# A change to a kernel

A Trainium2 kernel in Tile. Each change is traced through the code before it is run; then its result is given, and at the end why.

## The inputs

From the reference program:

~~~python
kernel_name = 'mk_gnn_preln_d1_gnn_r8_719f78'
~~~

The reference program's inputs, by name, type and shape:

~~~text
x: float32 [12500, 128]
src: int32 [212500]
dst: int32 [212500]
edge_attr_128: float32 [212500, 128]
edge_weight1: float32 [212500, 1]
L0_gnn_Wq: float32 [128, 128]
L0_gnn_bq: float32 [128]
L0_gnn_Wk: float32 [128, 128]
L0_gnn_bk: float32 [128]
L0_gnn_Wv: float32 [128, 128]
L0_gnn_bv: float32 [128]
L0_gnn_Wo: float32 [128, 128]
L0_gnn_bo: float32 [128]
L0_gnn_lam: float32 []
~~~

## The kernel

This version passes the check below. Parts that the changes do not touch are left out, as marked.

~~~python
from contextlib import ExitStack
import concourse.bass as bass
import concourse.tile as tile
from concourse import mybir
from concourse._compat import with_exitstack
F32 = mybir.dt.float32
BF = mybir.dt.bfloat16
I32 = mybir.dt.int32
AF = mybir.ActivationFunctionType
ALU = mybir.AluOpType
AX = mybir.AxisListType
PSUM = bass.MemoryType.PSUM
# ... lines 13 to 20 left out
def general_path(ctx: ExitStack, tc: tile.TileContext, x, src, dst, edge_attr,
                              edge_weight, Wq, bq, Wk, bk, Wv, bv, Wo, bo, lam, out):
    nc = tc.nc
    N, F = x.shape
    E = src.shape[0]
    P = 128
    NH = -(-N // P)
# ... lines 28 to 32 left out
    B = 4
# ... lines 34 to 40 left out
    consts = ctx.enter_context(tc.tile_pool(name="consts", bufs=1))
# ... lines 42 to 52 left out
    nc.vector.tensor_scalar(ident_hi, ident, float(P), None, op0=ALU.mult)
    earlier = consts.tile([P, P], F32, name="earlier")
    nc.vector.tensor_scalar(earlier, jp, 0.0, None, op0=ALU.is_lt)
    later = consts.tile([P, P], F32, name="later")
    nc.vector.tensor_scalar(later, jp, 0.0, None, op0=ALU.is_gt)
    slots = consts.tile([P, P], BF, name="slots")
    nc.gpsimd.iota(slots, pattern=[[1, P]], base=0, channel_multiplier=0,
                   allow_small_or_imprecise_dtypes=True)
# ... lines 61 to 67 left out
    end = consts.tile([P, NH], F32, name="end")
# ... lines 69 to 87 left out
    with tc.tile_pool(name="wload", bufs=2) as wload, \
            tc.tile_pool(name="wps", bufs=2, space=PSUM) as wps:
# ... lines 90 to 105 left out
    with tc.tile_pool(name="prep", bufs=1) as prep:
# ... lines 107 to 135 left out
    with tc.tile_pool(name="node", bufs=2) as node, \
            tc.tile_pool(name="node_ps", bufs=2, space=PSUM) as node_ps, \
            tc.tile_pool(name="hist", bufs=4) as hist, \
            tc.tile_pool(name="hist_ps", bufs=1, space=PSUM) as hist_ps:
# ... lines 140 to 175 left out
        nc.tensor.matmul(before_ps, later, upto[:, NH - 1:NH], start=True, stop=True)
        before = hist.tile([P, 1], F32, name="before", bufs=1)
        nc.vector.tensor_copy(before, before_ps)
        nc.vector.tensor_scalar(end, upto, before, None, op0=ALU.add)
        nc.vector.tensor_sub(start, end, degree)
    def to_rows(pool, at, shape, name):
        p = shape[0]
        a = pool.tile([P] + shape[1:], I32, name=name + "_a")
        b = pool.tile([P] + shape[1:], I32, name=name + "_b")
        c = pool.tile([P] + shape[1:], I32, name=name + "_c")
# ... lines 186 to 192 left out
    with tc.tile_pool(name="work", bufs=3) as work, \
            tc.tile_pool(name="tables", bufs=3) as tables, \
            tc.tile_pool(name="edge_ps", bufs=1, space=PSUM) as edge_ps:
        whole = edge_attr[:J * P, :].rearrange("(p j) f -> p j f", p=P)
        table = start
        for j, nb, p in groups:
            ea = work.tile([P, B, F], F32, name="ea", bufs=4)
# ... lines 200 to 203 left out
            qq = work.tile([P, B, 2, F], F32, name="qq", bufs=4)
# ... lines 205 to 209 left out
            oh_lo, oh_hi = one_hots(work, j, nb, p)
# ... lines 211 to 221 left out
            loT = work.tile([P, B, P], F32, name="loT", bufs=2)
# ... lines 223 to 225 left out
            at = work.tile([P, 2, B], F32, name="at")
            for b in range(nb):
# ... lines 228 to 230 left out
                same = work.tile([P, P], F32, name="same", bufs=2)
# ... lines 232 to 235 left out
            for b in range(nb):
                own = work.tile([P, NH], F32, name="own", bufs=2)
# ... lines 238 to 240 left out
            place = work.tile([P, B], I32, name="place")
            nc.vector.tensor_add(place[:p, :nb], at[:p, 0, :nb], at[:p, 1, :nb])
            row = to_rows(work, place[:p, :nb], [p, nb], "row")
            eT_ps = edge_ps.tile([P, B, P], F32, name="eT_ps", bufs=2)
            for b in range(nb):
                nc.tensor.transpose(eT_ps[:, b, :p], ea[:p, b, :], ident[:p, :p])
            eT = work.tile([P, B, P], F32, name="eT", bufs=2)
            nc.scalar.copy(eT[:, :nb, :p], eT_ps[:, :nb, :p])
            k_ps = edge_ps.tile([P, B, F], F32, name="k_ps", bufs=2)
            nc.tensor.matmul(k_ps[:p, :nb, :], ones[:, :p], bk_row[:, :nb, :], start=True, stop=False)
            for b in range(nb):
                nc.tensor.matmul(k_ps[:p, b, :], eT[:, b, :p], wk, start=False, stop=(b == nb - 1))
            prod = work.tile([P, B, 3, F], F32, name="prod", bufs=2)
# ... lines 254 to 256 left out
            line = work.tile([P, B, R], F32, name="line")
# ... lines 258 to 274 left out
    with tc.tile_pool(name="scan", bufs=2) as scan, \
            tc.tile_pool(name="scan_ps", bufs=2, space=PSUM) as scan_ps, \
            tc.tile_pool(name="back_ps", bufs=2, space=PSUM) as back_ps:
# ... lines 278 to 338 left out
    with tc.tile_pool(name="ends", bufs=1) as ends, \
            tc.tile_pool(name="fin", bufs=2) as fin, \
            tc.tile_pool(name="fin_ps", bufs=2, space=PSUM) as fin_ps:
# ... lines 342 to 344 left out
        some = ends.tile([P, NH], F32, name="some")
        nc.vector.tensor_scalar(some, degree, 0.0, None, op0=ALU.is_gt)
        for g in range(4):
# ... lines 348 to 350 left out
            nc.vector.tensor_scalar(e_g, end, float((g + 1) * Q), None, op0=ALU.min)
# ... lines 352 to 420 left out
def ordered_path(ctx: ExitStack, tc: tile.TileContext, flag, x, src, dst, edge_attr, edge_weight,
                 Wq, bq, Wk, bk, Wv, bv, Wo, bo, lam, out):
    nc = tc.nc
    N, F = x.shape
    E = src.shape[0]
    P = 128
    NI = -(-N // P)
    NP = P * NI
    BE, JN = 512, 4
    NB = -(-E // BE)
    S = 5
    T = (NB + S - 1) // S
    G = T - 1
    RB = 4
    RW = NB // RB
    RC = RB * BE
    EL = E - (NB - 1) * BE
    assert S * G + 1 == NB and NB % RB == 0 and EL % JN == 0
    W = 38
    K3 = 3 * W
    H3 = 3 * HEADS
    R = S * H3
    HEAD = 64
    NU, CU = NI // 2, 7
    CH = 2 * CU
    UN = 2 * P
    LAST = N // 2 - (NU - 1) * P
    assert NI % 2 == 0 and NU % CU == 0 and N % 2 == 0 and 96 <= LAST < P
    START, RATE, NEAR = round(G * BE * N / E), BE * N // E, 90
    PACE, CLOSE = BE * N / E, 60
    def parts_of(u):
        return [s for s in range(S)
                if (s == 0 or START * s - NEAR < UN * (u + 1))
                and (s == S - 1 or UN * u <= START * (s + 1) + NEAR)]
    def stored_at(u):
        of = parts_of(u)
        t = -(-(UN * (u + 1) + NEAR - START * of[0]) // RATE)
        return t + 2 if len(of) == 1 and t < T else None
    dram = ctx.enter_context(tc.tile_pool(name="dram", bufs=1, space=DRAM))
    q_table = dram.tile([NP, F], F32, name="q_table")
    q3_table = dram.tile([3 * NP, F], BF, name="q3_table")
    rel_d = dram.tile([NB, BE], BF, name="rel_d")
    base_d = dram.tile([NB], I32, name="base_d")
    far_d = dram.tile([NB * BE + JN], BF, name="far_d")
    sums = [dram.tile([NP, 2, 2 * H3], F32, name=f"sums{i}") for i in range(S)]
    consts = ctx.enter_context(tc.tile_pool(name="consts", bufs=1))
    jp = consts.tile([P, P], I32, name="jp")
    nc.gpsimd.iota(jp, pattern=[[1, P]], base=0, channel_multiplier=-1)
    ident = consts.tile([P, P], F32, name="ident")
    nc.vector.tensor_scalar(ident, jp, 0.0, None, op0=ALU.is_equal)
    third = consts.tile([P, 1], F32, name="third")
    threes = consts.tile([P, W], F32, name="threes")
    nc.gpsimd.iota(threes, pattern=[[3, W]], base=0, channel_multiplier=-1,
                   allow_small_or_imprecise_dtypes=True)
    blocks = consts.tile([RW, RB], F32, name="blocks")
    nc.gpsimd.iota(blocks, pattern=[[1, RB]], base=0, channel_multiplier=RB,
                   allow_small_or_imprecise_dtypes=True)
    nc.vector.tensor_scalar(threes, threes, 0.0, None, op0=ALU.is_le)
    nc.vector.tensor_reduce(third, threes, AX.X, ALU.add)
    before = consts.tile([P, 1], F32, name="before")
    nc.vector.tensor_scalar(before, third, -1.0, None, op0=ALU.mult)
    ones3 = consts.tile([3, P], BF, name="ones3")
    nc.vector.memset(ones3, 1.0)
    eps = consts.tile([P, 1], F32, name="eps")
    nc.vector.memset(eps, EPS)
    wq, wv, wk, wo = [consts.tile([P, F], F32, name=n) for n in ("wq", "wv", "wk", "wo")]
    b3 = consts.tile([3, 3, F], BF, name="b3")
    bv3, bk3, bo3 = [b3[:, i, None, :].to_broadcast([3, JN, F]) for i in range(3)]
    bq_all = consts.tile([P, F], F32, name="bq_all")
    inv = consts.tile([P, NI], F32, name="inv")
    shift = consts.tile([P, NI], F32, name="shift")
    blank = jp.bitcast(F32)[:, :2 * 2 * H3]
    src_i = consts.tile([P, NB, JN], I32, name="src_i")
    att_t = consts.tile([P, NB, JN], F32, name="att_t")
    K4 = 1 + S * JN
    shows = consts.tile([K4, JN, S, W], BF, name="shows")
    ends_t = [consts.tile([K4, P], BF, name=f"ends_t{i}") for i in range(2)]
    for to in ends_t:
        nc.vector.memset(to[0:1, :], 1.0)
    bases = consts.tile([1, NB], I32, name="bases")
    marks = consts.tile([RW, 4, RB], F32, name="marks")
# ... lines 502 to 508 stand in the diff
    load = edges.enter_context(tc.tile_pool(name="load", bufs=2))
    pinned = {}
    def pin(inst):
        engine = str(inst.ins.engine)
        if engine in pinned:
            tc.add_manual_dep(inst.ins, pinned[engine], mybir.DependencyInfo(
                mybir.DependencyClass.NoSync, mybir.DependencyReason.DATA), reason="in order")
        pinned[engine] = inst.ins.name
        return inst
    def rows_in(to, t, q):
        top, cut = (RW - 1) * RC, 96
        pin(q.dma_start(to[0:cut, :], t[:cut * RC].rearrange("(r c) -> r c", c=RC)))
        pin(q.dma_start(to[cut:RW - 1, :], t[cut * RC:top].rearrange("(r c) -> r c", c=RC)))
        pin(q.dma_start(to[RW - 1:RW, :E - top], t[None, top:E]))
    qqs, st, eas, behind, base_v, places = {}, {}, {}, {}, {}, {}
    def block_rows(t):
        lo = t if t < G else t - 1
        return lo, slice(0, S * G) if t < G else slice(1, S * G + 1)
    def fetch(t):
        if t >= T:
            return
        far = load.tile([R, BE + 1], BF, name="far", bufs=4)
        lo = t * BE
        of = bass.AP(far_d.tensor, far_d.offset + lo, [[G * BE, S], [0, H3], [1, BE + 1]])
        pin(nc.sync.dma_start(far, of))
        _, base_v[t] = nc.values_load_multi_w_load_instructions(
            bases[0:1, t:t + (S - 1) * G + 1:G], engines=[mybir.EngineType.SP], min_val=0, max_val=N - 1,
            skip_runtime_bounds_check_because="the indices of nodes are below N")
        st[t] = dict(far=far)
    def fetch_places(t):
        if t >= G:
            return
        at, part = block_rows(t)
        relb = places[t] = load.tile([P, S, BE], BF, name="relb")
        pin(nc.sync.dma_start(relb, rel_d[part].rearrange("(s b) e -> s b e", b=G)
                              [None, :, at, :].to_broadcast([P, S, BE])))
    def fetch_rows(t, of=range(S)):
        if t >= G:
            return
        if 0 in of:
            st[t]["win"] = load.tile([K3, S, F], BF, name="win")
        for s in of:
            win = pin(nc.sync.dma_start(st[t]["win"][:, s, :],
                                        q3_table[bass.ds(base_v[t][s] * 3, K3), :]))
            apart(win, [term_stores[u] for u in units_of(s, t)])
    def units_of(s, t):
        at = PACE * (s * G + t)
        lo, hi = at - CLOSE, at + CLOSE + W
        return range(max(0, int(lo // UN)), min(NU - 1, int(hi // UN)) + 1)
    term_stores = {}
    def apart(inst, keep=()):
        tc.declare_no_dep(inst.ins, group="terms", keep=keep,
                          reason="rows of other nodes, as checked")
        tc.add_to_no_dep_group("terms", inst.ins)
    def put_terms(u, q3):
        put = pin(nc.sync.dma_start(
            q3_table[3 * u * UN:3 * (u + 1) * UN, :].rearrange("(p k) f -> p (k f)", k=6),
            q3.rearrange("p k t f -> p (k t f)")))
        apart(put)
        term_stores[u] = put.ins
    due_at = {}
    for t in range(G):
        for s in range(S):
            for u in units_of(s, t):
                due_at.setdefault(u, t)
    first_units = [u for u in sorted(due_at, key=lambda u: (due_at[u], u)) if due_at[u] < 5]
    other_units = [u for u in sorted(due_at, key=lambda u: (due_at[u], u)) if due_at[u] >= 5]
    def fetch_edges(t):
        if t < G:
            ea = eas[t] = load.tile([P, S, JN * F], F32, name="ea")
            pin(nc.sync.dma_start(
                ea, edge_attr[:end * BE, :].rearrange("(s b p j) f -> p s b (j f)", s=S, b=G, p=P)
                [:, :, t, :]))
    def gather(g, of=range(JN)):
        if g < end:
            if 0 in of:
                qqs[g] = gath.tile([P, JN, F], F32, name="qq")
            qq = qqs[g]
            s, t = g % S, g // S
            for j in of:
# ... lines 589 to 596 left out
                if (g - LOOK, j) in behind:
                    tc.add_manual_dep(rows.ins, behind[g - LOOK, j], mybir.DependencyInfo(
# ... lines 599 to 601 left out
    def fetch_few():
        few["i"] = consts.tile([EL, 2], I32, name="few_i")
        for i, t in enumerate((src, dst)):
            pin(nc.sync.dma_start(few["i"][:, i:i + 1], t[end * BE:, None]))
    def gather_few():
        rows = gath.tile([P, JN, F], F32, name="qq")[:EL]
        few["q"], few["ea"] = rows[:, 0:2, :], rows[:, 2, :]
        pin(nc.sync.dma_start(few["ea"], edge_attr[end * BE:, :]))
# ... lines 610 to 623 left out
    with tc.tile_pool(name="prep", bufs=1) as prep, \
            tc.tile_pool(name="node", bufs=2) as node, \
            tc.tile_pool(name="prep_ps", bufs=2, space=PSUM) as prep_ps, \
            tc.tile_pool(name="node_ps", bufs=3, space=PSUM) as node_ps:
# ... lines 628 to 681 left out
        def turn_edges(of, to, which=range(RB)):
# ... lines 683 to 690 left out
            return prep.tile([P, RC], BF, name="of", bufs=2)[:RW]
# ... lines 692 to 826 left out
        for g in range(-2, GN + max(RAW, len(new) + 1)):
# ... lines 828 to 839 left out
            if g == 16:
                fetch_edges(0)
                fetch_few()
            r = g - GN
            if r == -1:
                for b in range(RAW, LOOK):
# ... lines 846 to 876 left out
    class Nodes:
# ... lines 878 to 883 left out
            for i, u in enumerate(self.of):
                unit_in(self.x[:, 2 * i:2 * i + 2, :], u)
        def load_sums(self, to=None, more=None):
            self.ab = fin.tile([P, JN, 2, 2 * H3], F32, name="ab", bufs=3) if to is None else to
            for i, u in enumerate(self.of):
                both = slice(2 * i, 2 * i + 2)
                of = parts_of(u)
                def rows(s):
                    return (sums[s][u * UN:(u + 1) * UN].rearrange("(p k) i c -> p k (i c)", p=P))
                pin(nc.sync.dma_start(self.ab[:, both].rearrange("p k i c -> p k (i c)"), rows(of[0])))
                if len(of) > 1:
                    pin(nc.scalar.dma_start(more[:, both].rearrange("p k i c -> p k (i c)"), rows(of[1])))
        def normalize(self, lo, hi):
            if lo == 0 and self.h is None:
                self.h = fin.tile([P, JN, F], F32, name="h", bufs=4)
            for b in range(lo, min(hi, self.n)):
                n = 2 * self.of[b // 2] + b % 2
                pin(nc.scalar.activation(self.h[:, b, :], self.x[:, b, :], AF.Relu,
                                         bias=shift[:, n:n + 1], scale=inv[:, n:n + 1]))
        def scores(self):
            n = self.n
            score = self.score = fin.tile([P, JN, HEADS], F32, name="score")
            scores_of(self.ab[:, :n], score[:, :n])
        def turn(self, to):
            for b in range(self.n):
                pin(nc.tensor.transpose(to[:, b, :], self.h[:, b, :], ident))
            if self.hT is None:
                self.hT = fin.tile([P, JN, P], F32, name="hT")
            pin(nc.scalar.copy(self.hT[:, :self.n], to[:, :self.n]))
        def product(self, to, bias, w):
            pin(nc.tensor.matmul(to[:, :self.n, :], ones3, bias[:, :self.n, :], start=True, stop=False))
            for b in range(self.n):
                pin(nc.tensor.matmul(to[:, b, :], self.hT[:, b, :], w, start=False,
                                     stop=(b == self.n - 1)))
        def project_v(self, to):
            self.held = to
            self.product(to, bv3, wv)
        def weigh(self, to):
            pin(nc.vector.tensor_mul(
                self.h[:, :self.n, :].rearrange("p n (h d) -> p (n h) d", d=DIM),
                to[:, :self.n, :].rearrange("p n (h d) -> p (n h) d", d=DIM),
                self.score[:, :self.n, :].rearrange("p n h -> p (n h)")[:, :, None]
                .to_broadcast([P, self.n * HEADS, DIM])))
        def project_o(self, to):
            n = self.n
            self.product(to, bo3, wo)
            o = self.h[:, :n]
            self.held = to
            pin(nc.scalar.activation(o, to[:, :n], AF.Copy, scale=SLOPE))
        def add_x(self, engine):
            n, to = self.n, self.held
            o, y = self.h[:, :n], self.x[:, :n]
            pin(nc.vector.tensor_max(o, o, to[:, :n]))
            pin(engine.tensor_add(y, o, y))
        def store(self):
            for i, u in enumerate(self.of):
                y = self.x[:, 2 * i:2 * i + 2, :].rearrange("p k f -> p (k f)")
                if u < NU - 1:
                    pin(nc.sync.dma_start(units(out, u, 1, F)[:, 0, :], y))
                else:
                    pin(nc.sync.dma_start(out[u * UN:, :].rearrange("(p k) f -> p (k f)", k=2),
                                          y[:LAST, :]))
    pairs, todo = {}, sorted((stored_at(u), u) for u in range(NU) if stored_at(u) is not None)
    for t in range(0, T - 1, 2):
        if len(todo) > 1 and todo[1][0] <= t:
            pairs[t] = Nodes([todo.pop(0)[1], todo.pop(0)[1]])
    rest = [u for _, u in todo] + [u for u in range(NU) if stored_at(u) is None]
    rest = [Nodes(rest[i:i + 2]) for i in range(0, len(rest), 2)]
    with tc.tile_pool(name="work", bufs=2) as work, \
            tc.tile_pool(name="scan", bufs=2) as scan, \
            tc.tile_pool(name="ps", bufs=1, space=PSUM) as ps:
        kqs, eTs, qds, ohs, lTs, prods = {}, {}, {}, {}, {}, {}
        def bank(g, i):
            if g not in kqs:
                kqs[g] = ps.tile([P, 2, JN, F], F32, name="kq_ps", bufs=2)
            return kqs[g][:, i]
        def one_hots(g):
            if g < end:
                oh = ohs[g] = work.tile([K3, BE], BF, name="oh", bufs=5)
                d = places[g // S][:K3, g % S, :]
# ... lines 964 to 973 stand in the diff
            k_ps = bank(g, 0)
            pin(nc.tensor.matmul(k_ps, ones3, bk3, start=True, stop=False))
            for j in range(JN):
                pin(nc.tensor.matmul(k_ps[:, j, :], eTs[g][:, j, :], wk, start=False,
                                     stop=(j == JN - 1)))
            del eTs[g]
        def spread_q(g):
            s, d = g % S, st[g // S]
            qd_ps = bank(g, 1)
# ... lines 983 to 989 stand in the diff
            s, t = g % S, g // S
            if s == 0:
                lTs[t] = scan.tile([P, JN, S, H3], F32, name="lT", bufs=3)
            if s % 2 == 0:
                prods[0] = work.tile([P, JN, 2, 3, F], F32, name="prod", bufs=1)
            prod = prods[0][:, :, s % 2]
            pin(nc.vector.tensor_mul(prod[:, :, 2, :], qds[g], kqs[g][:, 0]))
            pin(nc.vector.tensor_mul(prod[:, :, 0:2, :],
                                     qqs[g][:, :, None, :].to_broadcast([P, JN, 2, F]),
                                     kqs[g].rearrange("p i j f -> p j i f")))
            if s % 2 == 1 or s == S - 1:
                lo = s - s % 2
                pin(nc.vector.tensor_reduce(
                    lTs[t][:, :, lo:s + 1, :].rearrange("p j s c -> p j (s c)"),
                    prods[0][:, :, :s + 1 - lo].rearrange("p j s i (h d) -> p j (s i h) d", d=DIM),
                    AX.X, ALU.add))
            del kqs[g], qds[g], qqs[g]
        last = {}
        ends_ab = scan.tile([P, len(rest) * JN, 2, 2 * H3], F32, name="ends_ab", bufs=1)
        for i in range(2):
# ... lines 1010 to 1016 stand in the diff
            l_ps = small([R, P, JN], "l_ps")
            for j in range(JN):
                pin(nc.tensor.transpose(l_ps[:, :, j], lTs[t][:, j].rearrange("p s c -> p (s c)"),
                                        ident))
            st[t]["l"] = l_ps.rearrange("r p j -> r (p j)")
            if t == 0:
                l_few = scan.tile([R, HEAD], F32, name="l_few", bufs=1)
                pin(nc.scalar.copy(l_few, st[t]["l"][:, :HEAD]))
                pin(nc.sync.dma_start(l_end[:R - H3, :], l_few[H3:, :]))
        def logits_few():
            eT_ps = small([P, EL], "few_ps")
            pin(nc.tensor.transpose(eT_ps, few["ea"], ident[:EL, :EL]))
            eT = scan.tile([P, EL], F32, name="few_eT", bufs=1)
            pin(nc.scalar.copy(eT, eT_ps))
            k_ps = small([EL, F], "few_ps")
            pin(nc.tensor.matmul(k_ps, ones3[:, :EL], b3[:, 1, :], start=True, stop=False))
            pin(nc.tensor.matmul(k_ps, eT, wk, start=False, stop=True))
            prod = scan.tile([EL, 3, F], F32, name="few_prod", bufs=1)
            for i in range(2):
                pin(nc.vector.tensor_mul(prod[:, 2 * i, :], few["q"][:, i, :], k_ps))
            pin(nc.vector.tensor_mul(prod[:, 1, :], few["q"][:, 0, :], few["q"][:, 1, :]))
            l = scan.tile([EL, H3], F32, name="few_l", bufs=1)
            pin(nc.vector.tensor_reduce(l, prod.rearrange("p i (h d) -> p (i h) d", d=DIM), AX.X,
                                        ALU.add))
            l_ps = small([H3, EL], "few_ps")
            pin(nc.tensor.transpose(l_ps, l, ident[:EL, :EL]))
            lT = scan.tile([H3, EL], F32, name="few_lT", bufs=1)
            pin(nc.scalar.copy(lT, l_ps))
            pin(nc.sync.dma_start(l_end[R - H3:, :EL], lT))
        def scan_on(t):
            d = st[t]
            n = BE if t < G else HEAD
            u = d["u"] = scan.tile([R, BE], F32, name="u", bufs=2)
            pin(nc.vector.tensor_tensor_scan(u[:, :n], d["far"][:, :n], d["l"] if t < G else l_end,
                                             last.get("u", -FAR), op0=ALU.add, op1=ALU.max))
            last["u"] = u[:, BE - 1:]
            if t > 0:
                head = st[t - 1]["head"] = scan.tile([R, HEAD], F32, name="head")
                pin(nc.vector.tensor_tensor_scan(head[:, ::-1], d["far"][:, HEAD:0:-1],
                                                 u[:, HEAD - 1::-1], -FAR, op0=ALU.add, op1=ALU.max))
        def spread_far(t):
            far_ps = st[t]["far_ps"] = small([R, BE], "far_ps")
            pin(nc.scalar.copy(far_ps, st[t]["far"][:, 1:]))
        def scan_back(t):
            d = st[t]
            if t < G:
                m = d["m"] = scan.tile([R, BE], F32, name="m")
                far = d["far"][:, BE:0:-1] if "far_ps" not in d else d["far_ps"][:, ::-1]
                pin(nc.vector.tensor_tensor_scan(m[:, ::-1], far, d["u"][:, ::-1],
                                                 d["head"][:, 0:1], op0=ALU.add, op1=ALU.max))
            else:
                head = st[t - 1]["head"]
                m = d["m"] = scan.tile([R, HEAD], F32, name="m_end", bufs=1)
                pin(nc.vector.tensor_sub(m, head, l_end))
        held = {}
        def other_terms(t, s):
            if s == 0 and other_units and due_at[other_units[0]] <= t + 5:
                held["u"] = other_units.pop(0)
            if not held:
                return
            u = held["u"]
            if s == 0:
                held["q"] = work.tile([P, 2, F], F32, name="more_q", bufs=1)
                pin(nc.sync.dma_start(held["q"].rearrange("p k f -> p (k f)"),
                                      units(q_table, u, 1, F)[:, 0, :]))
            elif s == 2:
                q3 = held["q3"] = work.tile([P, 2, 3, F], BF, name="more_q3", bufs=1)
                pin(nc.scalar.copy(q3[:, :, 0, :], held["q"]))
                pin(nc.vector.tensor_sub(held["q"], held["q"], q3[:, :, 0, :]))
            elif s == 3:
                pin(nc.scalar.copy(held["q3"][:, :, 1, :], held["q"]))
                pin(nc.vector.tensor_sub(held["q3"][:, :, 2, :], held["q"], held["q3"][:, :, 1, :]))
                put_terms(u, held["q3"])
                held.clear()
        def examine():
            n = 5
            seen = scan.tile([RW, n, RB], F32, name="seen", bufs=1)
            base, top, first, prev = [marks[:, i] for i in range(4)]
            pin(nc.vector.tensor_sub(seen[:, 0], top, base))
            pin(nc.vector.tensor_scalar(seen[:, 0], seen[:, 0], float(W) - 0.5, None, op0=ALU.is_gt))
# ... lines 1097 to 1104 left out
            some = scan.tile([RW, 1], F32, name="some", bufs=1)
            pin(nc.vector.tensor_reduce(some, seen.rearrange("r i a -> r (i a)"), AX.X, ALU.max))
            some_ps = small([1, RW], "some_ps")
# ... lines 1108 to 1123 left out
        def turn_max(t):
            d = st[t]
            n, width = (P, BE) if t < G else (HEAD // JN, HEAD)
            m_ps = d["mT"] = small([P, JN, R], "m_ps")
            for j in range(JN):
                pin(nc.tensor.transpose(m_ps[:n, j, :], d["m"][:, j:width:JN], ident[:R, :R]))
        def powers(t):
            d = st[t]
            back = d["back"] = work.tile([P, JN, S, 2, H3], F32, name="back")
# ... lines 1133 to 1153 left out
        def show_ends(t):
            sel = st[t]["sel"] = work.tile([P, JN, S, W], F32, name="sel", bufs=3)
            for i in range(0, JN, 2):
                d = small([P, 2, S, W], "d_ps")
# ... lines 1158 to 1163 left out
        def to_rows(t):
            d = st[t]
            n = P if t < G else HEAD // JN
            w_ps = small([3 * W, 2, 3, 2 * H3], "w_ps")
            for i, (lo, _) in enumerate(trios):
                for j in range(JN):
                    pin(nc.tensor.matmul(w_ps[:, i].rearrange("p s c -> p (s c)"),
                                         d["sel"][:n, j, lo:lo + 3, :].rearrange("p s w -> p (s w)"),
                                         d["back"][:n, j, lo:lo + 3].rearrange("p s i c -> p (s i c)"),
                                         start=(i == 0 and j == 0), stop=(i == 1 and j == JN - 1)))
            rows = work.tile([3 * W, 2, 3, 2 * H3], F32, name="rows")
            pin(nc.scalar.copy(rows, w_ps))
            d["rows"] = rows
        def put_rows(t, of=range(S)):
            for i, (lo, own) in enumerate(trios):
                for k in own:
                    s = lo + k
                    if s not in of:
                        continue
                    first = 1 if t == 0 and s > 0 else 0
                    upto = 1 if t == T - 1 and s < S - 1 else W
                    pin(nc.sync.dma_start(
                        sums[s][first:NP][bass.ds(base_v[t][s], upto - first), t % 2, :],
                        st[t]["rows"][k * W + first:k * W + upto, i, k, :]))
            if S - 1 in of:
                del st[t], base_v[t]
        def later(f, t, *more):
            if 0 <= t < T:
                f(t, *more)
        def nodes_before(t, s):
            new, old = pairs.get(t - t % 2), pairs.get(t - t % 2 - 2)
            if new and t % 2 == 1 and s == 4:
                new.project_v(small([P, JN, F], "node_ps"))
            if old and t % 2 == 0 and s == 4:
                old.project_o(small([P, JN, F], "node_ps"))
        def nodes_between(t, s):
            new, old = pairs.get(t - t % 2), pairs.get(t - t % 2 - 2)
            even = t % 2 == 0
            if new and even and s == 0:
                new.load_x()
            if new and even and s == 2:
                new.normalize(0, 2)
            if new and even and s == 3:
                new.load_sums()
                new.normalize(2, 4)
            if new and not even and s == 0:
                new.scores()
            if new and not even and s == 1:
                new.turn(small([P, JN, P], "node_ps"))
            if new and not even and s == 4:
                new.weigh(new.held)
            if old and even and s == (1 if t < T else 2):
                old.turn(small([P, JN, P], "node_ps"))
            if old and even and s == 4:
                old.add_x(nc.vector)
            if old and not even and s == 0:
                old.store()
        starts = (0, 1, 3, 4, 6)
        assert len(rest) <= len(starts)
        late, turned = {}, {2: (0, 1), 5: (2, 3), 7: (4,)}
        def halves(n=2):
            return [gath.tile([P, JN, F], F32, name="qq") for _ in range(n)]
        def begin_rest(at):
            if at in turned:
                late.update(zip(turned[at], halves(len(turned[at]))))
            for r, (of, begin) in enumerate(zip(rest, starts)):
                if at == begin:
                    to, of.h = halves()
                    of.load_x(to)
                if at == begin + 2:
                    of.normalize(0, 4)
                if at == begin + 3:
                    of.hT = late[r]
                    of.turn(small([P, JN, P], "node_ps"))
            if at == BEGIN - 1:
                for of in rest:
                    of.more = None
                    if any(len(parts_of(u)) > 1 for u in of.of):
                        more = gath.tile([P, JN, F], F32, name="qq").rearrange("p j f -> p (j f)")
                        of.more = more[:, :of.n * 4 * H3].rearrange(
                            "p (k i c) -> p k i c", k=of.n, i=2)
                        pin(nc.gpsimd.memset(of.more, 0.0))
# ... lines 1246 to 1252 stand in the diff
        def more_banks():
            both = ps.tile([P, 2, JN, F], F32, name="kq_ps", bufs=2)
            banks.extend([both[:, 0], both[:, 1]])
        products = str(mybir.EngineType.PE)
        fetch(1)
        fetch_rows(0)
        fetch_places(1)
        fetch_rows(1)
        one_hots(0)
        turn(0)
# ... lines 1263 to 1283 stand in the diff
            if s == 0:
                if t > 0:
# ... lines 1286 to 1292 stand in the diff
                    logits_few()
            elif s == 2:
                later(turn_max, t - 2)
                later(powers, t - 2)
                fetch_places(t + 2)
            elif s == 3:
                later(show_ends, t - 2)
                later(weigh_powers, t - 2)
                other_terms(t, s)
                fetch(t + 2)
            else:
                later(to_rows, t - 2)
            ahead, k = (t + 2, s - 3) if s > 2 else (t + 1, s + 2)
            if ahead > 1:
                fetch_rows(ahead, [k])
            later(put_rows, t - 2 if s == 4 else t - 3, [(s + 1) % S])
            if t == G - 1:
                if 0 < s < 4:
                    select(G - 3 + s)
                elif s == 4:
                    for i in (G - 2, G - 1, G):
                        show_ends(i)
            behind[g + 1, 3] = pinned[products]
            nodes_between(t, s)
            if s < 3:
                other_terms(t, s)
            if g == 12 * S:
                examine()
            begin_rest(g - (end - BEGIN))
            if g < S:
                of = [u for u in range(NU) if g in parts_of(u)]
                pin(nc.scalar.dma_start(
                    sums[g][of[0] * UN:(of[0] + len(of)) * UN].rearrange(
                        "(n p) i c -> p n (i c)", p=P),
                    blank[:, None, :].to_broadcast([P, 2 * len(of), 2 * 2 * H3])))
        leaving, last_pair = pairs[G - 3], pairs[G - 1]
        leaving.store()
        put_rows(G - 3, range(1, S))
        turn_logits(G - 1)
        last_pair.scores()
        last_pair.turn(small([P, JN, P], "node_ps"))
        scan_on(G - 1)
        hold(rest[0], True)
        more_banks()
        last_pair.project_v(banks.pop(0))
        scan_back(G - 2)
        turn_max(G - 2)
        scan_on(G)
        scan_back(G - 1)
        turn_max(G - 1)
        scan_back(G)
        turn_max(G)
        for t in (G - 2, G - 1, G):
            powers(t)
        for t in (G - 2, G - 1, G):
            weigh_powers(t)
        last_pair.weigh(last_pair.held)
        for t in (G - 2, G - 1, G):
            to_rows(t)
            put_rows(t)
        for r, of in enumerate(rest):
            of.load_sums(ends_ab[:, r * JN:r * JN + of.n], of.more)
        hold(rest[1])
        more_banks()
        for r in (2, 3):
            hold(rest[r])
        banks.append(last_pair.held)
        hold(rest[4])
        last_pair.turn(small([P, JN, P], "node_ps"))
        last_pair.project_o(small([P, JN, F], "node_ps"))
        last_pair.add_x(nc.vector)
        last_pair.store()
        ab = ends_ab[:, :sum(of.n for of in rest)]
        for r, of in enumerate(rest):
            if of.more is not None:
                some = ends_ab[:, r * JN:r * JN + of.n]
                pin(nc.vector.tensor_add(some, some, of.more))
        score = scan.tile([P, len(rest) * JN, HEADS], F32, name="end_score", bufs=1)
        scores_of(ab, score[:, :ab.shape[1]])
        for r, of in enumerate(rest):
            of.score = score[:, r * JN:(r + 1) * JN]
        for r in range(len(rest) + 2):
            if r < len(rest):
                rest[r].weigh(rest[r].held)
            if 0 <= r - 1 < len(rest):
                rest[r - 1].turn(small([P, JN, P], "node_ps"))
            if 0 <= r - 2:
                rest[r - 2].project_o(small([P, JN, F], "node_ps"))
# ... lines 1381 to 1396 left out
def kernel(**inputs):
# ... lines 1398 to 1404 left out
    for name in _INS:
        a = _np.ascontiguousarray(inputs[name])
        arrays[f"in_{name}_dram"] = a
        args.append(nc.dram_tensor(f"in_{name}_dram", a.shape, _mybir.dt.from_np(a.dtype), kind="ExternalInput").ap())
    for i, (shape, dtype) in enumerate(_OUTS):
        dt = _mybir.dt.from_np(_np.dtype(dtype))
        args.append(nc.dram_tensor(f"out_{i}_dram", shape, dt, kind="ExternalOutput").ap())
# ... lines 1412 to 1416 left out
~~~

## The check

Each version is built for the chip and then run in the instruction-level simulator with its race detector on. The run must end, and the outputs must be finite and agree with the reference within bounds. A version can fail by a data race, a semaphore race, a deadlock, NaN or inf, wrong values, a read of memory that it has not written, or a refusal by the build. The simulator fills memory that was never written with NaN and refuses most reads of bytes that still belong to an earlier tile. Tile gives a tile its slot at its first write; tiles of one tag take their slots in the order in which the code first writes them, while other ready work may be reordered; a deadlock over slots is found when the kernel is built.

## Change 1, to the kernel above

~~~diff
--- before.py
+++ after.py
@@ -502,7 +502,7 @@
     worst = consts.tile([RW, 1], F32, name="worst")
     LEAD, RAW = 2, 6
     raw_i = consts.tile([P, LEAD, S, JN], I32, name="raw_i")
-    LOOK, QQ, BEGIN = 15, 22, 12
+    LOOK, QQ, BEGIN = 15, 18, 12
     end = S * G
     edges = ctx.enter_context(ExitStack())
     gath = edges.enter_context(tc.tile_pool(name="gath", bufs=QQ))
@@ -964,10 +964,10 @@
                 pin(nc.scalar.activation(d, d, AF.Abs, bias=before[:K3]))
                 pin(nc.scalar.activation(oh, d, AF.Relu, bias=1.0, scale=-1.0))
         def turn(g):
-            eT_ps = ps.tile([P, JN, P], F32, name="eT_ps", bufs=1)
+            eT_ps = ps.tile([P, JN, P], F32, name="eT_ps", bufs=2)
             for j in range(JN):
                 pin(nc.tensor.transpose(eT_ps[:, j, :], eas[g // S][:, g % S, j * F:(j + 1) * F], ident))
-            eT = work.tile([P, JN, P], F32, name="eT", bufs=2)
+            eT = work.tile([P, JN, P], F32, name="eT", bufs=4)
             pin(nc.scalar.copy(eT, eT_ps))
             eTs[g] = eT
         def project(g):
@@ -983,7 +983,7 @@
             for j in range(JN):
                 pin(nc.tensor.matmul(qd_ps[:, j, :], ohs[g][:, j * P:(j + 1) * P],
                                      d["win"][:, s, :], start=(j == 0), stop=(j == JN - 1)))
-            qds[g] = work.tile([P, JN, F], F32, name="qd")
+            qds[g] = work.tile([P, JN, F], F32, name="qd", bufs=3)
             pin(nc.scalar.copy(qds[g], qd_ps))
             del ohs[g]
         def logits(g):
@@ -1010,7 +1010,7 @@
             ends_t.append(scan.tile([K4, P], BF, name=f"ends_t{i + 2}", bufs=1))
             nc.vector.memset(ends_t[-1][0:1, :], 1.0)
         def small(shape, name):
-            return ps.tile(shape, F32, name=name, tag="small", bufs=3)
+            return ps.tile(shape, F32, name=name, tag="small", bufs=2)
         l_end = scan.tile([R, HEAD], F32, name="l_end", bufs=1)
         nc.vector.memset(l_end, 0.0)
         def turn_logits(t):
@@ -1246,7 +1246,7 @@
         banks = []
         def hold(of, apart=False):
             if apart:
-                of.held = ps.tile([P, JN, F], F32, name="eT_ps", bufs=1)
+                of.held = ps.tile([P, JN, F], F32, name="eT_ps", bufs=2)
             else:
                 of.held = banks.pop(0)
             of.product(of.held, bv3, wv)
@@ -1263,21 +1263,24 @@
         project(0)
         spread_q(0)
         turn(1)
+        turn(2)
         one_hots(1)
         one_hots(2)
         for g in range(end):
             s, t = g % S, g // S
             nodes_before(t, s)
             gather(g + LOOK)
-            if s == 0:
-                fetch_edges(t + 1)
+            if g == 0:
+                fetch_edges(1)
+            if s == 2:
+                fetch_edges(t + 2)
             if g + 1 < end:
                 project(g + 1)
                 behind[g + 1, 0] = pinned[products]
                 spread_q(g + 1)
                 behind[g + 1, 1] = pinned[products]
-            if g + 2 < end:
-                turn(g + 2)
+            if g + 3 < end:
+                turn(g + 3)
                 behind[g + 1, 2] = pinned[products]
             logits(g)
             one_hots(g + 3)
@@ -1286,7 +1289,6 @@
                     turn_logits(t - 1)
                     scan_on(t - 1)
                 later(select, t - 2)
-                later(spread_far, t - 2)
             elif s == 1:
                 later(scan_back, t - 2)
                 if t == 1:
~~~

### Trace

1. The diff, in order.
- `QQ` goes from 22 to 18. This is the slot count of pool `gath`, tag `qq`, at 2048 bytes per partition each.
- `eT_ps` gets 2 PSUM slots instead of 1. SBUF `eT` gets 4 instead of 2.
- `qd` gets 3 slots instead of the pool's 2.
- Tag `small` gets 2 PSUM slots instead of 3.
- `hold(..., True)` declares `eT_ps` with bufs 2.
- `turn(2)` is added before the loop, and the loop turns `g + 3` instead of `g + 2`.
- `fetch_edges(1)` runs at g=0, and `fetch_edges(t + 2)` at s=2.
- `later(spread_far, t - 2)` is removed.

2. PSUM banks. `kq_ps` is `[P, 2, 4, 128]` F32, or 4096 bytes, 2 banks, times 2 slots = 4. `eT_ps` takes 2 and `small` takes 2, a total of 8. Before it was 4+1+3 = 8. SBUF falls by 4 x 2048 in `gath` and grows by 2 x 2048 for `eT` and 2048 for `qd`, a net fall. Space closes.

3. `ea` has 2 slots. Can the fetch for t+2 overwrite rows still needed? At s=2 the loop has already issued `turn(5t+4)`, at trip 5t+1, so the slot of ea t has its last reader earlier in the code. The same trip then needs `turn(5t+5)`, which reads `eas[t+1]`, fetched at s=2 of t-1 or at g=0. First trips: `turn(2)` reads `eas[0]`; g=2 turns 5 from `eas[1]`; g=7 turns 10 from `eas[2]`, fetched at g=2. Last trip: `g + 3 < end` stops at end-1, and `fetch_edges` guards `t < G`. Closed.

4. `eT` at trip g: `project(g+1)` consumes g+1, g+2 stays, g+3 is written. Three are held out of 4. `eTs` has every key when `project` deletes it. `qd` is used one or two deep against 3. The `behind` keys still exist where used, since `gather` tests `in behind`.

5. `spread_far` removed. `scan_back` takes `d["far"][:, BE:0:-1] if "far_ps" not in d`, the same values from SBUF. Is far(t-2) still live? It is read at s=1; `fetch(t + 2)` at s=3 is the fifth tile on 4 slots and waits for that reader. Both SBUF tensor inputs, `far` and `u`, start at partition 0, so the quadrant hazard that the Trainium skill's VectorE page describes does not arise. Closed.

6. `small` with 2 slots. At s=4 `node_ps` is held from `nodes_before` to `weigh` or `add_x`. Between them come `w_ps` or the `d_ps` tiles of `show_ends`, each copied out in its turn as far as printed: two at once. At the end `turn_max(G-2)`, `turn_max(G-1)`, `turn_max(G)` put three `m_ps` ahead of `powers`. The third waits for the reader of the first, `powers(G-2)`. That reader needs the first `m_ps` and follows the scans on its queue; the scans need no third `m_ps`. The printed lines show no cycle, but the rest of `powers` is left out.

7. `qq` in the steady state. At trip g, `gather(g + 15)` makes g..g+15 live, 16 tiles. `gather_few` adds one, used until `logits_few` at t=1. That is 17 of 18. Closed.

8. `qq` at the end of the loop. A tile takes its slot at first write. For starts (0, 1, 3, 4, 6), x is written at the start, h two trips later, hT three later. After trip end-12+k, 11-k gathered tiles are left.
- k=3: 8+6 = 14.
- k=6: 5+12 = 17.
- k=7: 4+13 = 17.
- k=9: 2+15 = 17.
- k=11: 0+15, and then one `more` tile per group with a two-part unit.

The 15 are kept: x until `add_x` and the store, h until `add_x`, hT until the `project_o` after the last `turn`, which reuses it because `self.hT` is not None.

9. How many `more` tiles, m? Slots leave room for 18-15 = 3. `len(rest)` is 5, since `hold(rest[4])` runs and `len(rest) <= len(starts)`. A unit has two parts when it meets START*s ± 90, a span of 180 against units of 256. The asserts demand NU % 7 == 0 and 96 <= LAST < 128. Trying the admissible sizes with START near N/5:
- NU=35, N about 8930: START 1786, spans [1696,1876], [3482,3662], [5268,5448], [7054,7234]; units 6,7, 13,14, 20,21, 27,28. Eight units, so m >= 4.
- NU=42, N about 10700: units 8, 16,17, 24,25, 33 have two parts. With RATE about 25, units 7 and 32 reach t >= T, giving groups (8,16), (17,24), (25,32), (33,41) after the one that holds unit 7: m = 4.
- NU=49, N about 12500: 9,10, 19, 28,29, 38,39. Seven, so m >= 4.
- NU=28, N about 7130: 5, 10,11, 16,17, 21,22. Seven, so m >= 4.

The RATE in the NU=42 case is an estimate, but the other sizes do not need it.

10. Does the fourth `more` tile find a slot? `pin(nc.gpsimd.memset(of.more, 0.0))` is its first write, and the tag already holds 15+3 = 18. With QQ=22 there was room for 19 or 20. The slot must come from an x, h, hT or earlier `more`. An earlier `more` ends in `tensor_add(some, some, of.more)`, which sits in one pinned VectorE order ahead of `scores_of`. Could an earlier `more` be released first and rescue it? Its add is issued only after `of.load_sums(..., of.more)` for every group. In that loop the scalar queue's DMA into the fourth `more` is pinned before anything scalar after it. The first group's add also follows, in pinned VectorE order, `last_pair.add_x(nc.vector)`, which needs the `activation` of `project_o`, pinned on the scalar queue behind that DMA. The DMA waits for the memset, and the memset waits for the slot. The circle closes; x, h and hT end later still.

11. Weighing. Edge prefetch, `eT`, far reads and PSUM count hold; three `m_ps` on two slots is a lesser doubt. The leading fault is tag `qq`, needing 19 slots where 18 exist, with a release pinned behind the waiter. It rests on m being at least 4, which every size tried gives. The forecast is a slot deadlock found at build time.

Verdict before the run: it deadlocks (chance of passing: 13 in 100).

### Result

The version deadlocked.

~~~text
DeadlockException: Deadlock detected!
Tile qq_24101 (needed by I-24102, InstMemset from kernel.py::1245) is waiting for a slot of tag 'qq' (without tag= or offset=, a tile's tag is its name) of pool 'gath' (bufs=18); all of that tag's slots are held by qq_23593, qq_23594, qq_23636, qq_23637, qq_23685, qq_23686, qq_23737, qq_23738, qq_23782, qq_23783, qq_23834, qq_23835, qq_23895, qq_23896, qq_23939, qq_24095, qq_24097, qq_24099.
If the tiles on a line above must be live at the same time, raise bufs= for their tag or give some of them another tag.
  line 1414, in kernel: with _tile.TileContext(nc) as tc:
~~~

## Trying a fix

Steps 8 to 10 found it. The message's 18 holders of tag `qq` are the 15 x, h and hT tiles, `qq_23593` to `qq_23939`, plus three `more` tiles, `qq_24095`, `qq_24097` and `qq_24099`. The memset I-24102 of the fourth, `qq_24101`, needs a nineteenth slot; `QQ` gives 18.

~~~diff
--- before.py
+++ after.py
@@ -503,5 +503,5 @@
     LEAD, RAW = 2, 6
     raw_i = consts.tile([P, LEAD, S, JN], I32, name="raw_i")
-    LOOK, QQ, BEGIN = 15, 18, 12
+    LOOK, QQ, BEGIN = 15, 19, 12
     end = S * G
     edges = ctx.enter_context(ExitStack())
~~~

Nineteen slots hold the 15 kept tiles and four `more` tiles; a fifth group with a two-part unit would need a twentieth, but the sizes tried in step 9, grouped into five, give four. Space balances: three slots fewer in `gath` against two more of `eT` and one of `qd`, each 2048 bytes. The remaining risk is tag `small`, where three `m_ps` meet two slots before `powers`, whose body is left out. Passing is likelier than not. Chance of passing: 73 in 100.

The patched version passed the check.

The run confirms that 19 slots are enough, so there is no fifth `more` tile that needs its own, and that the space closes; the patched version was not run on a chip. Step 9 had grouped the units for NU=42 alone and gave only at least four for the other sizes, so the forecast of exactly four was less supported than the try says. The patch cures the fault. It gives up one slot of the cut in `QQ`, which is now 22 to 19, and keeps the rest of the change. Three `m_ps` on two `small` slots pass too.

## Why change 1 failed

The rule that decides the case comes from the message: tiles of one tag that must be live at the same time need that many `bufs`. Before the change, `QQ` at 22 left seven slots beside the 15 tiles that x, h and hT keep, more than the one `more` tile that each of the five groups of `rest` could ask for. The release chain of step 10 is read from the code; the message names only the slots.

On a chip. The build stops while the instructions are being ordered, so no program exists and nothing reaches a chip.

The trace in hindsight. Steps 8 to 10 decided it. Step 9 rested on trial sizes, with an estimated RATE for one of them. The message shows at least four `more` tiles, and the patched version, which passes with 19 slots, leaves no room for a fifth beside the kept tiles. Step 6 left open three `m_ps` on two `small` slots, with part of `powers` left out; the patched version keeps `bufs=2` for that tag and passes, which settles that doubt for the check. The deeper `turn`, the moved `fetch_edges` and the removed `spread_far` also stand in the patched version, though no run tested any of them alone.

To carry over. When `bufs` of a shared tag is cut, count the live tiles at every later reuse of that tag, the end-of-loop borrowing included, as well as the steady state, and follow the pinned order to see whether any release comes before the last first write.
